# A change to a kernel

A Trainium2 kernel in raw Bass. Each change is traced through the code before it is run; then its result is given, and at the end why.

## The inputs

From the reference program:

~~~python
kernel_name = 'mk_macaron_d1_jaxref_r2_1cf9a4'
~~~

The reference program's inputs, by name, type and shape:

~~~text
L0_attn_x: float32 [4, 2048, 512]
L0_attn_ln_w: float32 [512]
L0_attn_ln_b: float32 [512]
L0_attn_W_in: float32 [2048, 512]
L0_attn_W_conv: float32 [1024, 4]
L0_attn_b_conv: float32 [1024]
L0_attn_W_xproj: float32 [64, 1024]
L0_attn_W_dt: float32 [1024, 32]
L0_attn_b_dt: float32 [1024]
L0_attn_A_log: float32 [1024, 16]
L0_attn_D_skip: float32 [1024]
L0_attn_W_out: float32 [512, 1024]
L0_ffn_W_r: float32 [512, 512]
L0_ffn_W_k: float32 [512, 512]
L0_ffn_W_v: float32 [512, 512]
L0_ffn_mu_r: float32 [512]
L0_ffn_mu_k: float32 [512]
~~~

## The kernel

This version passes the check below. Parts that the changes do not touch are left out, as marked.

~~~python
from contextlib import ExitStack
import concourse.bass as bass
from concourse import mybir
ALU = mybir.AluOpType
ACT = mybir.ActivationFunctionType
F32 = mybir.dt.float32
I32 = mybir.dt.int32
P = 128
T = 128
SEG = T + 1
EPS = 1e-5
RSQRT_GUESS = 1597463007.0
NEWTON = 3
class Marks:
    def __init__(self, sem, names):
        self.sem, self.names = sem, names.split() if isinstance(names, str) else names
        assert len(set(self.names)) == len(self.names)
    def at(self, chunk, name):
        return chunk * len(self.names) + (self.names.index(name) + 1)
def due(value):
    return not isinstance(value, int) or value > 0
def build(nc, x, mu_r, mu_k, w_r, w_k, w_v, ln_w, ln_b, w_in, w_conv, b_conv, w_x, w_dt, b_dt,
          a_log, d_skip, w_out, out):
    BATCHES, L, D = x.shape
    E, NS = a_log.shape
    R = w_dt.shape[0]
    KC = w_conv.shape[1]
    B = 2
    PAIRS = BATCHES // B
    NCH = L // T * PAIRS
    W = B * T
    CT, ET = D // P, E // P
    HT = ET // 2
    TB = W // P
    NSTEP = 2 * NS
    XR = R + 2 * NS
    NEXP, NSTT = NSTEP * HT, NSTEP * TB
    RING = 4
    LAG = 2
    SAVE = 3
    BANKS = 4
    NBG = 2
    NG = NSTEP // NBG
    assert TB == 2 and CT == 4 and HT == 4 and T == P and PAIRS == 2 and R == 32 and NS == 16 and XR == 64
    with ExitStack() as ctx:
        def sb(name, shape, dt=F32):
            return ctx.enter_context(nc.sbuf_tensor(name, shape, dt))
        def ps(name, shape):
            return ctx.enter_context(nc.psum_tensor(name, shape, F32))
        def sem(name):
            return ctx.enter_context(nc.semaphore(name))
        h_rows = ps("h_rows", [P, 2, TB, 512])
        mm = ps("mm", [P, BANKS, 512])
        wr_sb, wk_sb, wv_sb = (sb(n, [P, CT, D]) for n in ("wr_sb", "wk_sb", "wv_sb"))
        win_sb = sb("win_sb", [P, CT, 2 * E])
        wx_sb = sb("wx_sb", [P, ET, XR])
        wdt_sb = sb("wdt_sb", [P, E])
        wout_sb = sb("wout_sb", [P, ET, D])
        ident = sb("ident", [P, P])
# ... lines 60 to 62 left out
        neg_a = sb("neg_a", [P, ET, NS])
# ... lines 64 to 81 left out
        gate = sb("gate", [P, ET, W])
        xdbl = sb("xdbl", [P, W])
        c_rows = sb("c_rows", [P, PAIRS, TB, NS])
        delta = sb("delta", [P, 2, HT, W])
        u = sb("u", [P, 2, HT, W])
        b_all = sb("b_all", [P, 2, NBG, W])
        decay = sb("decay", [P, 2, HT, B, SEG])
        h = sb("h", [P, RING, HT, B, SEG])
        state = sb("state", [P, PAIRS, NSTEP, HT, B])
        y_rows = sb("y_rows", [P, 2, TB, 512])
        b_dram = nc.dram_tensor("b_scratch", (NCH, NS * W), F32).ap()
        v_loaded = sem("v_loaded")
        wk_loaded, wr_loaded, wv_loaded = sem("wk_loaded"), sem("wr_loaded"), sem("wv_loaded")
        win_loaded, wx_loaded = sem("win_loaded"), sem("wx_loaded")
# ... lines 96 to 102 left out
        dbx_done = sem("dbx_done")
        scan_done = sem("scan_done")
        saved = sem("saved")
# ... lines 106 to 119 left out
        taps = [f"c{q}{c}" for q in range(KC - 1) for c in "ab"]
        m_dve = Marks(sem("mamba_dve"), ["st0", "st1", "mv0", "mv1", "in0", "in1", "ln0", "ln1"] + [
            t for do in "t0 t1 s0 s1 t2 t3 s2 s3".split()
            for t in ([q + do[1] for q in taps] if do[0] == "t" else ["silu" + do[1]])])
        m_pool = Marks(sem("mamba_pool"), ["v", "v2"] + newton + ["res"])
        h_pe = Marks(sem("half_pe"), "dt0_0 dt0_1 C sd0_0 sd0_1 dt1_0 dt1_1 sd1_0 sd1_1")
        h_act = Marks(sem("half_act"), "xa0 xb0 xc0 xd0 abs0 exp0 ln0 da0 db0 dc0 dd0 C ya0 yb0 "
                      "xa1 xb1 xc1 xd1 abs1 exp1 ln1 da1 db1 dc1 dd1 ya1 yb1")
        h_dve = Marks(sem("half_dve"), "delta0 delta1")
        h_pool = Marks(sem("half_pool"), "u0 u1")
        z_pe = Marks(sem("gate_pe"), "0 1 2 3")
        z_act = Marks(sem("gate_act"), "0 1 2 3")
        z_dve = Marks(sem("gate_dve"), "0 1 2 3")
        y_pe = Marks(sem("y_pe"), "T0 T1 T2 T3 o0 half1 o1")
        y_dve = Marks(sem("y_dve"), "g0 g1 g2 g3 x0 x1")
        GROUPS = [("f0T0", 1, f_act[0], "xn0"), ("f0T1", 1, f_act[0], "xn1"),
# ... lines 136 to 152 left out
        SLOTS = -(-len(GROUPS) // BANKS) * BANKS
        NUMBER = {g[0]: n for n, g in enumerate(GROUPS)}
        def bank(group):
            return mm[:, NUMBER[group] % BANKS, :]
# ... lines 157 to 168 left out
        def soft(hf):
            return u[:, 0, :, :].rearrange("p e w -> p (e w)") if hf == 0 else \
                ffn_row[1][:, :, :].rearrange("p b d -> p (b d)")
        def mix(i, q):
            return ffn_mix[i if q == 1 else 1 - i]
        def col3(t):
            return t.rearrange("p (b t) -> p b t", b=B)
        def fcol(i, ct, lo):
            return ffn_col[i][:, ct, :].rearrange("p (b s) -> p b s", b=B)[:, :, lo:lo + T]
        def run(body, eng):
            for it in (-2, -1, 0, 1):
                body(it, it % PAIRS)
            with eng.Fori(1, NCH // PAIRS - 1) as turn:
                for pair in range(PAIRS):
                    body(turn * PAIRS + pair, pair)
            for it in (NCH - 2, NCH - 1, NCH, NCH + 1):
                body(it, it % PAIRS)
        def has(it, off):
            return not isinstance(it, int) or 0 <= it + off < NCH
# ... lines 188 to 190 left out
            def rows_of(dram, k, pair, tb):
                return dram[B * pair + tb, bass.ds((k - pair) * (T // PAIRS), T), :]
# ... lines 193 to 227 left out
            def body(it, pair):
                if has(it, -2):
                    sp.wait_ge(f_pool[1].sem, f_pool[1].at(it - 2, "o"))
                    sp.sem_inc(passed_sp, 1)
                    for tb in range(TB):
                        sp.dma_start(rows_of(out, it - 2, pair, tb), xout[:, tb, :]).then_inc(out_stored, 16)
                if has(it, 0):
                    for j in range(2, 11):
                        load_b(it, j)
                if has(it, 2) and has(it, 1):
                    load_x(it + 2, pair)
                if has(it, 0):
                    for j in range(11, NG):
                        load_b(it, j)
                if has(it, 1):
                    sp.wait_ge(m_act.sem, m_act.at(it + 1, "xp"))
                    sp.sem_inc(passed_sp, 1)
                    sp.dma_start(b_dram[bass.ds(it + 1, 1), :].rearrange("o (n w) -> (o n) w", n=NS),
                                 xdbl[R:R + NS, :]).then_inc(b_stored, 16)
                    load_b(it + 1, 0)
                    load_b(it + 1, 1)
# ... lines 249 to 251 left out
        def _(pe):
            pe.wait_ge(init_pool, 3)
            def first(it):
                return isinstance(it, int) and it < 2
# ... lines 256 to 266 left out
            def ffn_turn(it, i, k):
                pe.wait_ge(f_act[i].sem, f_act[i].at(k, "ln1"))
                turn_rows(it, f"f{i}", ffn_row[i], f_pe[i])
# ... lines 270 to 292 left out
            def ffn_v(it, i, k, tb):
                pe.wait_ge(f_act[i].sem, f_act[i].at(k, "sq1"))
                if free := bank_free(it, f"f{i}v{tb}"):
                    pe.wait_ge(*free)
                if first(it):
                    pe.wait_ge(wv_loaded, 16)
                for ct in range(CT):
                    last = pe.matmul(bank(f"f{i}v{tb}"), ffn_col[i][:, ct, tb * P:(tb + 1) * P],
                                     wv_sb[:, ct, :], start=ct == 0, stop=ct == CT - 1)
                last.then_inc(f_pe[i].sem, 1)
            def mamba_turn(it, k):
                pe.wait_ge(m_dve.sem, m_dve.at(k, "in1"))
                turn_rows(it, "m", ffn_row[0], m_pe)
# ... lines 306 to 316 left out
            def xs(it, k, j, pair):
                pe.wait_ge(m_act.sem, m_act.at(k, "xn3"))
                project(it, f"xs{j}", 2 * j * P, m_pe, pair)
            def z(it, j, pair):
                project(it, f"z{j}", E + 2 * j * P, z_pe, pair)
# ... lines 322 to 333 left out
            def turn_c(it, k):
                pe.wait_ge(m_act.sem, m_act.at(k, "xp"))
                if free := bank_free(it, "C"):
                    pe.wait_ge(*free)
                for tb in range(TB):
                    last = pe.transpose(bank("C")[:, tb * P:(tb + 1) * P],
                                        xdbl[:, tb * P:(tb + 1) * P], ident[:, :])
                last.then_inc(h_pe.sem, 1)
            def dt_proj(it, k, hf, j):
                pe.wait_ge(m_act.sem, m_act.at(k, "xp"))
# ... lines 344 to 348 left out
                for c in range(2):
                    et = HT * hf + 2 * j + c
                    last = pe.matmul(o[:, c, :], wdt_sb[:, et * P:(et + 1) * P], xdbl[:, :],
                                     start=True, stop=True)
                last.then_inc(h_pe.sem, 1)
            def turn_skip(it, k, hf, tb):
                pe.wait_ge(h_act.sem, h_act.at(k, f"dd{hf}"))
                if free := bank_free(it, f"sd{hf}_{tb}"):
                    pe.wait_ge(*free)
                for e in range(HT):
                    last = pe.transpose(bank(f"sd{hf}_{tb}")[:, e * P:(e + 1) * P],
                                        ffn_mix[1][:, e, tb * P:(tb + 1) * P], ident[:, :])
                last.then_inc(h_pe.sem, 1)
            def turn_y(it, k, j):
                hf = j // 2
# ... lines 364 to 368 left out
                for c in range(2):
                    e = 2 * (j % 2) + c
                    for tb in range(TB):
                        last = pe.transpose(o[:, c, tb * P:(tb + 1) * P],
                                            y_rows[:, hf, tb, e * P:(e + 1) * P], ident[:, :])
                last.then_inc(y_pe.sem, 1)
            def out_proj(it, k, tb, part):
                if part == 0:
                    pe.wait_ge(y_dve.sem, y_dve.at(k, "g3"))
                    if free := bank_free(it, f"o{tb}"):
                        pe.wait_ge(*free)
                if first(it):
                    pe.wait_ge(wout_loaded, 16)
                gated, half = ((u[:, 1, :, :], 1), (ffn_col[1], 0))[part]
                for e in range(HT):
                    last = pe.matmul(bank(f"o{tb}"), gated[:, e, tb * P:(tb + 1) * P],
                                     wout_sb[:, HT * half + e, :], start=part == 0 and e == 0,
                                     stop=part == 1 and e == HT - 1)
                if part == 1 or tb == 1:
                    last.then_inc(y_pe.sem, 1)
            def turn_h(it, s, tb):
                if tb == 0:
                    if due(count := NSTEP * it + s + 1):
                        pe.wait_ge(scan_done, count)
                if due(count := NSTT * it + TB * (s - 2) + tb + 1):
                    pe.wait_ge(y_added, count)
                for e in range(HT):
                    last = pe.transpose(h_rows[:, s % 2, tb, e * P:(e + 1) * P],
                                        h[:, s % RING, e, tb, 1:SEG], ident[:, :])
                last.then_inc(h_turned, 1)
            def body(it, pair):
                scan, front, back = has(it, 0), has(it, 1), has(it, -1)
                f, b = it + 1, it - 1
                for s in range(NSTEP):
                    if scan:
# ... lines 404 to 417 left out
                    if scan and s in (7, 8):
                        dt_proj(it, it, 1, s - 7)
                    if front and s in (6, 7):
                        ffn_v(it, 0, f, s - 6)
                    if back and 8 <= s < 12:
                        out_proj(it, b, (s - 8) // 2, s % 2)
                    if front and s == 12:
                        mamba_turn(it, f)
                    if scan and s == 12:
                        z(it, 1, pair)
                    if front and s in (14, 15):
                        xs(it, f, s - 14, 1 - pair)
                    if scan and s == 14:
                        turn_skip(it, it, 1, 0)
                        turn_skip(it, it, 1, 1)
# ... lines 433 to 464 left out
        def _(act):
            act.wait_ge(v_loaded, 16 * 9)
            act.activation(neg_a[:, :, :], neg_a[:, :, :], ACT.Exp).then_inc(init_act, 1)
            act.wait_ge(init_act, 1)
            act.activation(neg_a[:, :, :], neg_a[:, :, :], ACT.Copy, scale=-1.0).then_inc(init_act, 1)
            act.wait_ge(init_act, 2)
            act.wait_ge(init_dve, 3)
            act.wait_ge(init_pool, 11)
            def ffn_norm(i, k, scanned=True):
# ... lines 474 to 479 left out
                else:
                    if due(count := f_pool[1].at(k - 1, "o")):
                        act.wait_ge(f_pool[1].sem, count)
                    act.wait_ge(h_dve.sem, h_dve.at(k + 1 if scanned else k, "delta1"))
                for tb in range(TB):
                    act.activation(ffn_row[i][:, tb, :], (xin, xout)[i][:, tb, :], ACT.Identity,
# ... lines 486 to 528 left out
            def ffn_tanh(i, k, tb):
                act.wait_ge(f_pe[i].sem, f_pe[i].at(k, f"r{tb}"))
                act.activation(ffn_row[i][:, tb, :], bank(f"f{i}r{tb}"), ACT.Tanh,
                               scale=0.5).then_inc(f_act[i].sem, 1)
            def ffn_relu2(i, k, j):
                act.wait_ge(f_pe[i].sem, f_pe[i].at(k, f"k{j}"))
                act.wait_ge(f_dve[i].sem, f_dve[i].at(k, "xr3"))
                o = ffn_col[i][:, 2 * j:2 * j + 2, 0:W]
                act.activation(o, bank(f"f{i}k{j}").rearrange("p (c w) -> p c w", c=2),
                               ACT.Relu).then_inc(f_act[i].sem, 1)
                act.wait_ge(f_act[i].sem, f_act[i].at(k, f"rel{j}"))
                act.activation(o, o, ACT.Square, scale=0.5).then_inc(f_act[i].sem, 1)
# ... lines 541 to 575 left out
            def conv_tanh(k, j):
                act.wait_ge(m_dve.sem, m_dve.at(k, f"c2b{j}"))
                if j >= 2:
                    act.wait_ge(m_dve.sem, m_dve.at(k, f"silu{j - 2}"))
                elif due(count := m_dve.at(k - 1, f"silu{j + 2}")):
                    act.wait_ge(m_dve.sem, count)
                act.activation(ffn_row[0][:, j % 2, :], xc2[:, 2 * j:2 * j + 2, :].rearrange("p c w -> p (c w)"),
                               ACT.Tanh, scale=0.5).then_inc(m_act.sem, 1)
# ... lines 584 to 591 left out
            def keep_c(k, pair):
                act.wait_ge(h_pe.sem, h_pe.at(k, "C"))
                if due(count := NSTT * (k - 1)):
                    act.wait_ge(y_added, count)
                act.activation(c_rows[:, pair, :, :],
                               bank("C").rearrange("p (q c) -> p q c", c=P)[:, 0:TB, R + NS:XR],
                               ACT.Copy).then_inc(h_act.sem, 1)
            def softplus_x(k, hf, j):
                if j == 0:
                    if due(count := NEXP * (k - 1) + NEXP // 2 * (hf + 1)):
                        act.wait_ge(decay_done, count)
                act.wait_ge(h_pe.sem, h_pe.at(k, f"dt{hf}_{j}"))
                for e in (2 * j, 2 * j + 1):
                    act.activation(delta[:, hf, e, :], bank(f"dt{hf}_{j}")[:, (e % 2) * W:(e % 2 + 1) * W],
                                   ACT.Identity,
                                   bias=evec[:, 1, HT * hf + e:HT * hf + e + 1]).then_inc(h_act.sem, 1)
            def softplus_exp(k, hf):
                if hf == 0:
                    if due(count := 2 * NSTEP * (k - 1) + NSTEP):
                        act.wait_ge(dbx_done, count)
                else:
                    if due(count := f_pool[1].at(k - 2, "o")):
                        act.wait_ge(f_pool[1].sem, count)
                    if due(count := h_dve.at(k - 1, "delta1")):
                        act.wait_ge(h_dve.sem, count)
                act.wait_ge(h_act.sem, h_act.at(k, f"xd{hf}"))
                act.activation(soft(hf), delta[:, hf, :, :].rearrange("p e w -> p (e w)"),
                               ACT.Abs).then_inc(h_act.sem, 1)
                act.wait_ge(h_act.sem, h_act.at(k, f"abs{hf}"))
                act.activation(soft(hf), soft(hf), ACT.Exp, scale=-1.0).then_inc(h_act.sem, 1)
            def softplus_ln(k, hf):
                act.wait_ge(h_act.sem, h_act.at(k, f"exp{hf}"))
                act.activation(soft(hf), soft(hf), ACT.Ln, bias=1.0).then_inc(h_act.sem, 1)
            def skip_columns(k, hf, fronted=True):
                if hf == 0:
                    act.wait_ge(f_pe[0].sem, f_pe[0].at(k, "r1"))
                    if due(count := f_pe[1].at(k - 2, "k1")):
                        act.wait_ge(f_pe[1].sem, count)
                    if due(count := h_pe.at(k - 1, "sd1_1")):
                        act.wait_ge(h_pe.sem, count)
                else:
                    if fronted:
                        act.wait_ge(f_pe[0].sem, f_pe[0].at(k + 1, "r1"))
                    act.wait_ge(h_pe.sem, h_pe.at(k, "sd0_1"))
                for e in range(HT):
                    et = HT * hf + e
                    act.activation(ffn_mix[1][:, e, :], xc2[:, et, :], ACT.Copy,
                                   scale=evec[:, 3, et:et + 1]).then_inc(h_act.sem, 1)
            def skip_rows(k, hf, tb):
                act.wait_ge(h_pe.sem, h_pe.at(k, f"sd{hf}_{tb}"))
                if due(count := y_pe.at(k - 1, f"T{2 * hf + 1}")):
                    act.wait_ge(y_pe.sem, count)
                act.activation(y_rows[:, hf, tb, :], bank(f"sd{hf}_{tb}"), ACT.Copy).then_inc(h_act.sem, 1)
            def gate_tanh(k, j):
                act.wait_ge(z_pe.sem, z_pe.at(k, f"{j}"))
                if due(count := y_dve.at(k - 1, f"g{j}")):
                    act.wait_ge(y_dve.sem, count)
                act.activation(gate[:, 2 * j:2 * j + 2, :].rearrange("p c w -> p (c w)"), bank(f"z{j}"),
                               ACT.Tanh, scale=0.5).then_inc(z_act.sem, 1)
            def decays(it, s):
                hf, n = divmod(s, NS)
                act.wait_ge(h_dve.sem, h_dve.at(it, f"delta{hf}"))
                if due(count := NSTEP * it + s - 1):
                    act.wait_ge(scan_done, count)
                for e in range(HT):
                    act.activation(decay[:, s % 2, e, :, 1:SEG], col3(delta[:, hf, e, :]), ACT.Exp,
                                   scale=neg_a[:, HT * hf + e, n:n + 1]).then_inc(decay_done, 1)
            def save(it, s, pair):
                if due(count := NSTEP * it + s + 1):
                    act.wait_ge(scan_done, count)
                if due(count := 2 * NSTEP * it + 2 * s + 1):
                    act.wait_ge(dbx_done, count)
                act.activation(state[:, pair, s, :, :], h[:, s % RING, :, :, T], ACT.Copy).then_inc(saved, 1)
            def body(it, pair):
                scan, front, back, ahead = has(it, 0), has(it, 1), has(it, -1), has(it, 2)
                f, b = it + 1, it - 1
                other = (pair + 1) % PAIRS
                for s in range(NSTEP):
                    if scan:
                        decays(it, s)
                    if s < SAVE:
                        if back:
                            save(b, NSTEP - SAVE + s, other)
                    elif scan:
                        save(it, s - SAVE, pair)
                    if back and s == 2:
# ... lines 678 to 686 left out
                            ffn_before(0, f, 0)
                    if scan and s == 4:
                        gate_tanh(it, 0)
                    if front:
                        if s in (4, 5):
                            ffn_relu2(0, f, s - 4)
                        if s in (10, 11):
                            ffn_tanh(0, f, s - 10)
                    if scan:
                        if s == 10:
                            softplus_x(it, 1, 0)
                        if s == 11:
                            softplus_x(it, 1, 1)
                            softplus_exp(it, 1)
                        if s == 11:
                            softplus_ln(it, 1)
                        if s == 13:
                            skip_columns(it, 1, front)
                    if front:
                        if s == 16:
                            mamba_columns(f, other)
                        if s == 17:
                            conv_start(f, 0, other)
# ... lines 710 to 749 left out
                    if front:
                        if s == 30:
                            softplus_ln(f, 0)
                        if s == 31:
                            skip_columns(f, 0)
                            keep_c(f, other)
            run(body, act)
        @block.vector
        def _(dve):
            dve.memset(decay[:, :, :, :, :], 0.0).then_inc(init_dve, 1)
            dve.wait_ge(v_loaded, 16 * 9)
            dve.tensor_scalar(vec[:, 2:4, :], vec[:, 0:2, :], -1.0, 1.0, ALU.mult,
                              ALU.add).then_inc(init_dve, 1)
            dve.tensor_scalar(evec[:, 3, :], evec[:, 2, :], 0.5, None, ALU.mult).then_inc(init_dve, 1)
            dve.wait_ge(init_dve, 3)
            def norm_stats(q, marks, k, src):
                for tb in range(TB):
                    dve.bn_stats(stats[q][:, tb, :], src[:, tb, :]).then_inc(marks.sem, 1)
                for tb in range(TB):
                    dve.wait_ge(marks.sem, marks.at(k, f"st{tb}"))
                    dve.sem_inc(passed_dve, 1)
                    dve.bn_aggr(mv[q][:, tb, :], stats[q][:, tb, :]).then_inc(marks.sem, 1)
            def normalise(q, pool_marks, marks, k, src, dst, r0):
                dve.wait_ge(pool_marks.sem, pool_marks.at(k, f"y{NEWTON - 1}"))
                for tb in range(TB):
                    dve.tensor_scalar(dst[:, tb, :], src[:, tb, :], mv[q][:, tb, 0:1],
                                      rs[q][:, r0 + tb:r0 + tb + 1], ALU.subtract,
                                      ALU.mult).then_inc(marks.sem, 1)
            def ffn_stats(i, k, src):
                if due(count := f_pool[i].at(k - 1, "mean")):
                    dve.wait_ge(f_pool[i].sem, count)
                norm_stats(i, f_dve[i], k, src)
            def ffn_mix_in(i, k, q):
                for ct in range(CT):
                    dve.wait_ge(f_act[i].sem, f_act[i].at(k, f"{'pr' if q == 0 else 'pk'}{ct}"))
                    m = col3(mix(i, q)[:, ct, :])
                    dve.scalar_tensor_tensor(out=m, in0=fcol(i, ct, 1), scalar=vec[:, q, ct:ct + 1],
                                             in1=m, op0=ALU.mult, op1=ALU.add).then_inc(f_dve[i].sem, 1)
            def ffn_gate(i, k, tb):
                dve.wait_ge(f_pe[i].sem, f_pe[i].at(k, f"v{tb}"))
                dve.wait_ge(f_act[i].sem, f_act[i].at(k, f"th{tb}"))
                g = ffn_row[i][:, tb, :]
                dve.scalar_tensor_tensor(out=g, in0=g, scalar=1.0, in1=bank(f"f{i}v{tb}"), op0=ALU.add,
                                         op1=ALU.mult).then_inc(f_dve[i].sem, 1)
            def ffn_add(k, tb):
                dve.wait_ge(f_dve[0].sem, f_dve[0].at(k, f"g{tb}"))
                dve.tensor_tensor(xin[:, tb, :], ffn_row[0][:, tb, :], xin[:, tb, :],
                                  ALU.add).then_inc(f_dve[0].sem, 1)
            def mamba_inner(k):
                normalise(2, m_pool, m_dve, k, xin, ffn_row[0], TB)
            def mamba_outer(k, pair):
                if due(count := y_dve.at(k - 2, "x1")):
                    dve.wait_ge(y_dve.sem, count)
                normalise(2, m_pool, m_dve, k, xin, res[:, pair, :, :], 0)
            def conv_taps(k, j):
                for q in range(KC - 1):
                    for c in range(2):
# ... lines 807 to 812 left out
                        dve.scalar_tensor_tensor(out=o, in0=xs_pad[:, j % 2, c, :, q:q + T],
                                                 scalar=conv_sb[:, et, q:q + 1], in1=o, op0=ALU.mult,
                                                 op1=ALU.add).then_inc(m_dve.sem, 1)
            def conv_silu(k, j):
                dve.wait_ge(m_act.sem, m_act.at(k, f"th{j}"))
                o = xc2[:, 2 * j:2 * j + 2, :].rearrange("p c w -> p (c w)")
                dve.scalar_tensor_tensor(out=o, in0=ffn_row[0][:, j % 2, :], scalar=1.0, in1=o, op0=ALU.add,
                                         op1=ALU.mult).then_inc(m_dve.sem, 1)
            def softplus_sum(k, hf):
                dve.wait_ge(h_act.sem, h_act.at(k, f"ln{hf}"))
                d = delta[:, hf, :, :].rearrange("p e w -> p (e w)")
                dve.scalar_tensor_tensor(out=d, in0=d, scalar=0.0,
                                         in1=soft(hf), op0=ALU.max,
                                         op1=ALU.add).then_inc(h_dve.sem, 1)
            def gate_silu(k, j):
                dve.wait_ge(z_act.sem, z_act.at(k, f"{j}"))
                g = gate[:, 2 * j:2 * j + 2, :].rearrange("p c w -> p (c w)")
                dve.scalar_tensor_tensor(out=g, in0=g, scalar=1.0, in1=bank(f"z{j}"), op0=ALU.add,
                                         op1=ALU.mult).then_inc(z_dve.sem, 1)
            def gate_y(k, j):
                dve.wait_ge(y_pe.sem, y_pe.at(k, f"T{j}"))
# ... lines 834 to 838 left out
                else:
                    if due(count := 2 * NSTEP * (k + 1)):
                        dve.wait_ge(dbx_done, count)
                    o = u[:, 1, 2 * j - HT:2 * j - HT + 2, :]
                dve.tensor_tensor(o, gate[:, 2 * j:2 * j + 2, :],
                                  bank(f"YT{j}").rearrange("p (c w) -> p c w", c=2),
                                  ALU.mult).then_inc(y_dve.sem, 1)
            def out_add(k, tb, pair):
                dve.wait_ge(y_pe.sem, y_pe.at(k, f"o{tb}"))
                dve.wait_ge(m_pool.sem, m_pool.at(k, "res"))
                if due(count := 16 * TB * k):
                    dve.wait_ge(out_stored, count)
                dve.scalar_tensor_tensor(out=xout[:, tb, :], in0=bank(f"o{tb}"), scalar=0.5,
                                         in1=res[:, pair, tb, :], op0=ALU.mult,
                                         op1=ALU.add).then_inc(y_dve.sem, 1)
            def scan(it, s):
                if due(count := 2 * NSTEP * it + 2 * s + 2):
                    dve.wait_ge(dbx_done, count)
                if due(count := NEXP * it + HT * (s + 1)):
                    dve.wait_ge(decay_done, count)
                hs = h[:, s % RING, :, :, :].rearrange("p e b s -> p (e b s)")
                dve.tensor_tensor_scan(hs, decay[:, s % 2, :, :, :].rearrange("p e b s -> p (e b s)"),
                                       hs, 0.0, ALU.mult, ALU.add).then_inc(scan_done, 1)
            def add_y(it, s, tb, pair):
                hf, n = divmod(s, NS)
                if due(count := NSTT * it + TB * s + tb + 1):
                    dve.wait_ge(h_turned, count)
                if n == 0:
                    dve.wait_ge(h_act.sem, h_act.at(it, f"yb{hf}"))
                else:
                    if due(count := NSTT * it + TB * (s - 1) + tb + 1):
                        dve.wait_ge(y_added, count)
                yy = y_rows[:, hf, tb, :]
                dve.scalar_tensor_tensor(out=yy, in0=h_rows[:, s % 2, tb, :],
                                         scalar=c_rows[:, pair, tb, n:n + 1],
                                         in1=yy, op0=ALU.mult, op1=ALU.add).then_inc(y_added, 1)
            def body(it, pair):
                scn, front, back, ahead = has(it, 0), has(it, 1), has(it, -1), has(it, 2)
                f, b = it + 1, it - 1
                other = (pair + 1) % PAIRS
                for s in range(NSTEP):
                    if scn:
                        scan(it, s)
                    for tb in range(TB):
                        if s < LAG:
                            if back:
                                add_y(b, NSTEP - LAG + s, tb, other)
                        elif scn:
                            add_y(it, s - LAG, tb, pair)
                    if back and s == 0:
                        gate_y(b, 0)
# ... lines 890 to 901 left out
                    if back and s == 3:
                        gate_y(b, 2)
                        gate_y(b, 3)
                    if front:
                        if s == 9:
                            ffn_gate(0, f, 0)
                        if s == 9:
                            ffn_gate(0, f, 1)
                            ffn_add(f, 0)
                            ffn_add(f, 1)
                            dve.wait_ge(f_dve[0].sem, f_dve[0].at(f, "o1"))
                            if due(count := m_pool.at(f - 1, "v2")):
                                dve.wait_ge(m_pool.sem, count)
                            norm_stats(2, m_dve, f, xin)
                    if back and s == 11:
                        out_add(b, 0, other)
                    if scn and s == 11:
                        softplus_sum(it, 1)
                    if front and s == 11:
                        mamba_inner(f)
                    if back and s == 13:
                        out_add(b, 1, other)
                    if front and s == 13:
                        mamba_outer(f, other)
                    if back and s == 14:
# ... lines 927 to 953 left out
        def _(pool):
            pool.memset(ident[:, :], 0.0).then_inc(init_pool, 1)
            pool.memset(wdt_sb[:, :], 0.0).then_inc(init_pool, 1)
            pool.wait_ge(init_pool, 1)
            pool.affine_select(out=ident[:, :], in_=ident[:, :], compare_op=ALU.not_equal, fill=1.0,
                               base=0, pattern=[[-1, P]], channel_multiplier=1).then_inc(init_pool, 1)
            pool.memset(xdbl[:, :], 0.0).then_inc(init_pool, 1)
            pool.memset(state[:, :, :, :, :], 0.0).then_inc(init_pool, 1)
            pool.memset(xs_last[:, :, :, :, :], 0.0).then_inc(init_pool, 1)
            for i in range(2):
# ... lines 964 to 969 left out
            pool.affine_select(out=xscale[:, :], in_=xscale[:, :], compare_op=ALU.is_gt, fill=0.5,
                               base=R + NS, pattern=[[0, 1]], channel_multiplier=-1).then_inc(init_pool, 1)
            pool.wait_ge(init_pool, 11)
            def rsqrt(q, marks, k, n):
# ... lines 974 to 976 left out
                pool.tensor_scalar(y.bitcast(I32), v.bitcast(I32), -0.5, RSQRT_GUESS, ALU.mult,
                                   ALU.add).then_inc(marks.sem, 1)
                before = "guess"
                for i in range(NEWTON):
                    pool.wait_ge(marks.sem, marks.at(k, before))
                    pool.tensor_tensor(t, y, y, ALU.mult).then_inc(marks.sem, 1)
                    pool.wait_ge(marks.sem, marks.at(k, f"yy{i}"))
                    pool.tensor_tensor(t, t, v, ALU.mult).then_inc(marks.sem, 1)
                    pool.wait_ge(marks.sem, marks.at(k, f"vyy{i}"))
                    pool.sem_inc(passed_pool, 1)
                    pool.tensor_scalar(t, t, -0.5, 1.5, ALU.mult, ALU.add).then_inc(marks.sem, 1)
                    pool.wait_ge(marks.sem, marks.at(k, f"half{i}"))
                    pool.tensor_tensor(y, y, t, ALU.mult).then_inc(marks.sem, 1)
                    before = f"y{i}"
            def ffn_rstd(i, k):
                if due(count := f_act[i].at(k - 1, "ln1")):
                    pool.wait_ge(f_act[i].sem, count)
                pool.wait_ge(f_dve[i].sem, f_dve[i].at(k, "mv1"))
                pool.sem_inc(passed_pool, 1)
                pool.tensor_scalar(nv[i][:, 0:TB], mv[i][:, :, 1], 1.0, EPS, ALU.mult,
                                   ALU.add).then_inc(f_pool[i].sem, 1)
                rsqrt(i, f_pool[i], k, TB)
                pool.wait_ge(f_pool[i].sem, f_pool[i].at(k, f"y{NEWTON - 1}"))
                pool.tensor_tensor(shift[i][:, :], mv[i][:, :, 0], rs[i][:, 0:TB],
                                   ALU.mult).then_inc(f_pool[i].sem, 1)
                pool.wait_ge(f_pool[i].sem, f_pool[i].at(k, "mean"))
                pool.sem_inc(passed_pool, 1)
                pool.tensor_scalar(shift[i][:, :], shift[i][:, :], -1.0, 0.0, ALU.mult,
                                   ALU.add).then_inc(f_pool[i].sem, 1)
            def ffn_add(k):
                pool.wait_ge(f_dve[1].sem, f_dve[1].at(k, "g1"))
                pool.tensor_tensor(xout[:, :, :], xout[:, :, :], ffn_row[1][:, :, :],
                                   ALU.add).then_inc(f_pool[1].sem, 1)
            def mamba_rstd(k):
                if due(count := m_dve.at(k - 1, "ln1")):
                    pool.wait_ge(m_dve.sem, count)
                pool.wait_ge(m_dve.sem, m_dve.at(k, "mv1"))
                pool.sem_inc(passed_pool, 1)
                pool.tensor_scalar(nv[2][:, 0:TB], mv[2][:, :, 1], 1.0, EPS, ALU.mult,
                                   ALU.add).then_inc(m_pool.sem, 1)
                pool.tensor_scalar(nv[2][:, TB:2 * TB], mv[2][:, :, 1], 1.0 + EPS, EPS * EPS, ALU.mult,
                                   ALU.add).then_inc(m_pool.sem, 1)
                rsqrt(2, m_pool, k, 2 * TB)
            def make_res(k, pair):
                pool.wait_ge(m_dve.sem, m_dve.at(k, "ln1"))
                pool.tensor_tensor(res[:, pair, :, :], res[:, pair, :, :], xin[:, :, :], ALU.add).then_inc(m_pool.sem, 1)
            def make_u(k, hf):
                pool.wait_ge(h_dve.sem, h_dve.at(k, f"delta{hf}"))
                pool.wait_ge(m_dve.sem, m_dve.at(k, "silu3"))
                if hf == 1:
                    if due(count := y_pe.at(k - 1, "half1")):
                        pool.wait_ge(y_pe.sem, count)
                pool.tensor_tensor(u[:, hf, :, :], delta[:, hf, :, :], xc2[:, HT * hf:HT * (hf + 1), :],
                                   ALU.mult).then_inc(h_pool.sem, 1)
            def products(it, s, pair):
                hf, n = divmod(s, NS)
                if due(count := NSTT * it + TB * (s - RING + 1)):
                    pool.wait_ge(h_turned, count)
                    pool.sem_inc(passed_pool, 1)
                if due(count := NSTEP * it + s - RING + 1):
                    pool.wait_ge(saved, count)
                    pool.sem_inc(passed_pool, 1)
                pool.tensor_copy(h[:, s % RING, :, :, 0], state[:, pair, s, :, :]).then_inc(dbx_done, 1)
                j = s // NBG
                if s % NBG == 0:
                    pool.wait_ge(b_loaded[j % 2], it * (16 * NG // 2) + 16 * (j // 2 + 1))
                if n == 0:
                    pool.wait_ge(h_pool.sem, h_pool.at(it, f"u{hf}"))
                bb = b_all[:, j % 2, s % NBG, :].rearrange("p (b t) -> p b t", b=B)
                pool.tensor_tensor(h[:, s % RING, :, :, 1:SEG],
                                   u[:, hf, :, :].rearrange("p e (b t) -> p e b t", b=B),
                                   bb.unsqueeze(1).broadcast_to([P, HT, B, T]),
                                   ALU.mult).then_inc(dbx_done, 1)
            def body(it, pair):
                scn, front, back, ahead = has(it, 0), has(it, 1), has(it, -1), has(it, 2)
                f, b = it + 1, it - 1
                for s in range(NSTEP):
                    if scn:
                        products(it, s, pair)
                    if has(it, -2) and s == 2:
                        ffn_add(it - 2)
                    if front and s == 11:
                        mamba_rstd(f)
                    if scn and s == 15:
                        make_u(it, 1)
                    if back and s == 17:
                        ffn_rstd(1, b)
                    if front and s == 18:
                        make_res(f, (pair + 1) % PAIRS)
                    if ahead and s == 27:
                        ffn_rstd(0, it + 2)
                    if front and s == 31:
                        make_u(f, 0)
            run(body, pool)
def kernel(L0_attn_x, L0_attn_ln_w, L0_attn_ln_b, L0_attn_W_in, L0_attn_W_conv, L0_attn_b_conv,
           L0_attn_W_xproj, L0_attn_W_dt, L0_attn_b_dt, L0_attn_A_log, L0_attn_D_skip, L0_attn_W_out,
           L0_ffn_W_r, L0_ffn_W_k, L0_ffn_W_v, L0_ffn_mu_r, L0_ffn_mu_k):
    import numpy as np
    import concourse.bacc as bacc
    from concourse.bass_utils import run_bass_kernel_spmd
    def by_tile(v):
        return np.asarray(v).reshape(-1, P).T
    arrays = {
        "x": L0_attn_x, "mu_r": by_tile(L0_ffn_mu_r), "mu_k": by_tile(L0_ffn_mu_k),
        "w_r": np.asarray(L0_ffn_W_r).T, "w_k": np.asarray(L0_ffn_W_k).T,
        "w_v": np.asarray(L0_ffn_W_v).T, "ln_w": by_tile(L0_attn_ln_w), "ln_b": by_tile(L0_attn_ln_b),
        "w_in": np.asarray(L0_attn_W_in).T, "w_conv": L0_attn_W_conv, "b_conv": by_tile(L0_attn_b_conv),
        "w_x": np.asarray(L0_attn_W_xproj).T, "w_dt": np.asarray(L0_attn_W_dt).T,
        "b_dt": by_tile(L0_attn_b_dt), "a_log": L0_attn_A_log, "d_skip": by_tile(L0_attn_D_skip),
        "w_out": np.asarray(L0_attn_W_out).T,
    }
    arrays = {f"in_{n}": np.ascontiguousarray(a) for n, a in arrays.items()}
    nc = bacc.Bacc("TRN2", target_bir_lowering=False, num_devices=1)
    args = [nc.dram_tensor(n, a.shape, mybir.dt.from_np(a.dtype), kind="ExternalInput").ap()
            for n, a in arrays.items()]
    out = nc.dram_tensor("out_0", tuple(L0_attn_x.shape), F32, kind="ExternalOutput").ap()
    build(nc, *args, out)
    r = run_bass_kernel_spmd(nc, [arrays], core_ids=[0])
    return r.results[0]["out_0"]
~~~

## The check

Each version is built for the chip and then run in the instruction-level simulator with its race detector on. The run must end, and the outputs must be finite and agree with the reference within bounds. A version can fail by a data race, a semaphore race, a deadlock, NaN or inf, wrong values, a read of memory that it has not written, or a refusal by the build. The simulator fills memory that was never written with NaN and refuses most reads of bytes that still belong to an earlier tile.

## Change 1, to the kernel above

~~~diff
--- before.py
+++ after.py
@@ -38,6 +38,7 @@
     RING = 4
     LAG = 2
     SAVE = 3
+    DBANKS = 2
     BANKS = 4
     NBG = 2
     NG = NSTEP // NBG
@@ -49,7 +50,8 @@
             return ctx.enter_context(nc.psum_tensor(name, shape, F32))
         def sem(name):
             return ctx.enter_context(nc.semaphore(name))
-        h_rows = ps("h_rows", [P, 2, TB, 512])
+        h_rows = ps("h_rows", [P, TB, 512])
+        decay = ps("decay", [P, DBANKS, 2, B, T])
         mm = ps("mm", [P, BANKS, 512])
         wr_sb, wk_sb, wv_sb = (sb(n, [P, CT, D]) for n in ("wr_sb", "wk_sb", "wv_sb"))
         win_sb = sb("win_sb", [P, CT, 2 * E])
@@ -85,8 +87,8 @@
         delta = sb("delta", [P, 2, HT, W])
         u = sb("u", [P, 2, HT, W])
         b_all = sb("b_all", [P, 2, NBG, W])
-        decay = sb("decay", [P, 2, HT, B, SEG])
-        h = sb("h", [P, RING, HT, B, SEG])
+        h = sb("h", [P, RING, HT, B, T])
+        carry = sb("carry", [P, 2, NS, HT, B])
         state = sb("state", [P, PAIRS, NSTEP, HT, B])
         y_rows = sb("y_rows", [P, 2, TB, 512])
         b_dram = nc.dram_tensor("b_scratch", (NCH, NS * W), F32).ap()
@@ -123,10 +125,10 @@
             for t in ([q + do[1] for q in taps] if do[0] == "t" else ["silu" + do[1]])])
         m_pool = Marks(sem("mamba_pool"), ["v", "v2"] + newton + ["res"])
         h_pe = Marks(sem("half_pe"), "dt0_0 dt0_1 C sd0_0 sd0_1 dt1_0 dt1_1 sd1_0 sd1_1")
-        h_act = Marks(sem("half_act"), "xa0 xb0 xc0 xd0 abs0 exp0 ln0 da0 db0 dc0 dd0 C ya0 yb0 "
-                      "xa1 xb1 xc1 xd1 abs1 exp1 ln1 da1 db1 dc1 dd1 ya1 yb1")
+        h_act = Marks(sem("half_act"), "xa0 xb0 xc0 xd0 abs0 exp0 ln0 da0 db0 dc0 dd0 C a00 ya0 yb0 "
+                      "xa1 xb1 xc1 xd1 abs1 exp1 ln1 a01 da1 db1 dc1 dd1 ya1 yb1")
         h_dve = Marks(sem("half_dve"), "delta0 delta1")
-        h_pool = Marks(sem("half_pool"), "u0 u1")
+        h_pool = Marks(sem("half_pool"), "xa0 u0 carry0 xa1 u1 carry1")
         z_pe = Marks(sem("gate_pe"), "0 1 2 3")
         z_act = Marks(sem("gate_act"), "0 1 2 3")
         z_dve = Marks(sem("gate_dve"), "0 1 2 3")
@@ -388,13 +390,13 @@
                     last.then_inc(y_pe.sem, 1)
             def turn_h(it, s, tb):
                 if tb == 0:
-                    if due(count := NSTEP * it + s + 1):
+                    if due(count := 2 * (NSTEP * it + s + 1)):
                         pe.wait_ge(scan_done, count)
-                if due(count := NSTT * it + TB * (s - 2) + tb + 1):
+                if due(count := NSTT * it + TB * (s - 1) + tb + 1):
                     pe.wait_ge(y_added, count)
                 for e in range(HT):
-                    last = pe.transpose(h_rows[:, s % 2, tb, e * P:(e + 1) * P],
-                                        h[:, s % RING, e, tb, 1:SEG], ident[:, :])
+                    last = pe.transpose(h_rows[:, tb, e * P:(e + 1) * P],
+                                        h[:, s % RING, e, tb, :], ident[:, :])
                 last.then_inc(h_turned, 1)
             def body(it, pair):
                 scan, front, back = has(it, 0), has(it, 1), has(it, -1)
@@ -648,27 +650,32 @@
                     act.wait_ge(y_dve.sem, count)
                 act.activation(gate[:, 2 * j:2 * j + 2, :].rearrange("p c w -> p (c w)"), bank(f"z{j}"),
                                ACT.Tanh, scale=0.5).then_inc(z_act.sem, 1)
-            def decays(it, s):
+            def first_decay(k, hf):
+                act.wait_ge(h_pool.sem, h_pool.at(k, f"xa{hf}"))
+                c = carry[:, hf, :, :, :].rearrange("p n e b -> p (n e b)")
+                act.activation(c, c, ACT.Exp).then_inc(h_act.sem, 1)
+            def decays(it, s, j):
                 hf, n = divmod(s, NS)
-                act.wait_ge(h_dve.sem, h_dve.at(it, f"delta{hf}"))
-                if due(count := NSTEP * it + s - 1):
+                q = 2 * s + j
+                if j == 0:
+                    act.wait_ge(h_dve.sem, h_dve.at(it, f"delta{hf}"))
+                if due(count := 2 * NSTEP * it + q - DBANKS + 1):
                     act.wait_ge(scan_done, count)
-                for e in range(HT):
-                    act.activation(decay[:, s % 2, e, :, 1:SEG], col3(delta[:, hf, e, :]), ACT.Exp,
+                for e in (2 * j, 2 * j + 1):
+                    act.activation(decay[:, q % DBANKS, e % 2, :, 1:T], col3(delta[:, hf, e, :])[:, :, 1:T], ACT.Exp,
                                    scale=neg_a[:, HT * hf + e, n:n + 1]).then_inc(decay_done, 1)
             def save(it, s, pair):
-                if due(count := NSTEP * it + s + 1):
+                if due(count := 2 * (NSTEP * it + s + 1)):
                     act.wait_ge(scan_done, count)
-                if due(count := 2 * NSTEP * it + 2 * s + 1):
-                    act.wait_ge(dbx_done, count)
-                act.activation(state[:, pair, s, :, :], h[:, s % RING, :, :, T], ACT.Copy).then_inc(saved, 1)
+                act.activation(state[:, pair, s, :, :], h[:, s % RING, :, :, T - 1], ACT.Copy).then_inc(saved, 1)
             def body(it, pair):
                 scan, front, back, ahead = has(it, 0), has(it, 1), has(it, -1), has(it, 2)
                 f, b = it + 1, it - 1
                 other = (pair + 1) % PAIRS
                 for s in range(NSTEP):
                     if scan:
-                        decays(it, s)
+                        decays(it, s, 0)
+                        decays(it, s, 1)
                     if s < SAVE:
                         if back:
                             save(b, NSTEP - SAVE + s, other)
@@ -700,6 +707,8 @@
                             softplus_exp(it, 1)
                         if s == 11:
                             softplus_ln(it, 1)
+                        if s == 13:
+                            first_decay(it, 1)
                         if s == 13:
                             skip_columns(it, 1, front)
                     if front:
@@ -753,6 +762,7 @@
                         if s == 31:
                             skip_columns(f, 0)
                             keep_c(f, other)
+                            first_decay(f, 0)
             run(body, act)
         @block.vector
         def _(dve):
@@ -851,13 +861,15 @@
                 dve.scalar_tensor_tensor(out=xout[:, tb, :], in0=bank(f"o{tb}"), scalar=0.5,
                                          in1=res[:, pair, tb, :], op0=ALU.mult,
                                          op1=ALU.add).then_inc(y_dve.sem, 1)
-            def scan(it, s):
-                if due(count := 2 * NSTEP * it + 2 * s + 2):
-                    dve.wait_ge(dbx_done, count)
-                if due(count := NEXP * it + HT * (s + 1)):
+            def scan(it, s, j):
+                q = 2 * s + j
+                if j == 0:
+                    if due(count := 2 * NSTEP * it + 2 * s + 2):
+                        dve.wait_ge(dbx_done, count)
+                if due(count := NEXP * it + 2 * (q + 1)):
                     dve.wait_ge(decay_done, count)
-                hs = h[:, s % RING, :, :, :].rearrange("p e b s -> p (e b s)")
-                dve.tensor_tensor_scan(hs, decay[:, s % 2, :, :, :].rearrange("p e b s -> p (e b s)"),
+                hs = h[:, s % RING, 2 * j:2 * j + 2, :, :].rearrange("p e b t -> p (e b t)")
+                dve.tensor_tensor_scan(hs, decay[:, q % DBANKS, :, :, :].rearrange("p e b t -> p (e b t)"),
                                        hs, 0.0, ALU.mult, ALU.add).then_inc(scan_done, 1)
             def add_y(it, s, tb, pair):
                 hf, n = divmod(s, NS)
@@ -869,7 +881,7 @@
                     if due(count := NSTT * it + TB * (s - 1) + tb + 1):
                         dve.wait_ge(y_added, count)
                 yy = y_rows[:, hf, tb, :]
-                dve.scalar_tensor_tensor(out=yy, in0=h_rows[:, s % 2, tb, :],
+                dve.scalar_tensor_tensor(out=yy, in0=h_rows[:, tb, :],
                                          scalar=c_rows[:, pair, tb, n:n + 1],
                                          in1=yy, op0=ALU.mult, op1=ALU.add).then_inc(y_added, 1)
             def body(it, pair):
@@ -877,9 +889,9 @@
                 f, b = it + 1, it - 1
                 other = (pair + 1) % PAIRS
                 for s in range(NSTEP):
-                    if scn:
-                        scan(it, s)
                     for tb in range(TB):
+                        if scn:
+                            scan(it, s, tb)
                         if s < LAG:
                             if back:
                                 add_y(b, NSTEP - LAG + s, tb, other)
@@ -1020,8 +1032,22 @@
             def make_res(k, pair):
                 pool.wait_ge(m_dve.sem, m_dve.at(k, "ln1"))
                 pool.tensor_tensor(res[:, pair, :, :], res[:, pair, :, :], xin[:, :, :], ALU.add).then_inc(m_pool.sem, 1)
+            def first_delta(k, hf):
+                pool.wait_ge(h_dve.sem, h_dve.at(k, f"delta{hf}"))
+                d0 = delta[:, hf, :, :].rearrange("p e (b t) -> p e b t", b=B)[:, :, :, 0]
+                pool.tensor_tensor(carry[:, hf, :, :, :],
+                                   neg_a[:, HT * hf:HT * (hf + 1), :].rearrange("p e n -> p n e")
+                                   .unsqueeze(3).broadcast_to([P, NS, HT, B]),
+                                   d0.unsqueeze(1).broadcast_to([P, NS, HT, B]),
+                                   ALU.mult).then_inc(h_pool.sem, 1)
+            def first_state(k, hf, pair):
+                pool.wait_ge(h_act.sem, h_act.at(k, f"a0{hf}"))
+                if due(count := NSTEP * (k - 2) + NS * (hf + 1)):
+                    pool.wait_ge(saved, count)
+                pool.tensor_tensor(carry[:, hf, :, :, :], carry[:, hf, :, :, :],
+                                   state[:, pair, NS * hf:NS * (hf + 1), :, :],
+                                   ALU.mult).then_inc(h_pool.sem, 1)
             def make_u(k, hf):
-                pool.wait_ge(h_dve.sem, h_dve.at(k, f"delta{hf}"))
                 pool.wait_ge(m_dve.sem, m_dve.at(k, "silu3"))
                 if hf == 1:
                     if due(count := y_pe.at(k - 1, "half1")):
@@ -1036,17 +1062,19 @@
                 if due(count := NSTEP * it + s - RING + 1):
                     pool.wait_ge(saved, count)
                     pool.sem_inc(passed_pool, 1)
-                pool.tensor_copy(h[:, s % RING, :, :, 0], state[:, pair, s, :, :]).then_inc(dbx_done, 1)
                 j = s // NBG
                 if s % NBG == 0:
                     pool.wait_ge(b_loaded[j % 2], it * (16 * NG // 2) + 16 * (j // 2 + 1))
                 if n == 0:
-                    pool.wait_ge(h_pool.sem, h_pool.at(it, f"u{hf}"))
+                    pool.wait_ge(h_pool.sem, h_pool.at(it, f"carry{hf}"))
                 bb = b_all[:, j % 2, s % NBG, :].rearrange("p (b t) -> p b t", b=B)
-                pool.tensor_tensor(h[:, s % RING, :, :, 1:SEG],
+                pool.tensor_tensor(h[:, s % RING, :, :, :],
                                    u[:, hf, :, :].rearrange("p e (b t) -> p e b t", b=B),
                                    bb.unsqueeze(1).broadcast_to([P, HT, B, T]),
                                    ALU.mult).then_inc(dbx_done, 1)
+                pool.wait_ge(dbx_done, 2 * NSTEP * it + 2 * s + 1)
+                first = h[:, s % RING, :, :, 0]
+                pool.tensor_tensor(first, first, carry[:, hf, n, :, :], ALU.add).then_inc(dbx_done, 1)
             def body(it, pair):
                 scn, front, back, ahead = has(it, 0), has(it, 1), has(it, -1), has(it, 2)
                 f, b = it + 1, it - 1
@@ -1057,16 +1085,22 @@
                         ffn_add(it - 2)
                     if front and s == 11:
                         mamba_rstd(f)
+                    if scn and s == 12:
+                        first_delta(it, 1)
                     if scn and s == 15:
                         make_u(it, 1)
+                        first_state(it, 1, pair)
                     if back and s == 17:
                         ffn_rstd(1, b)
                     if front and s == 18:
                         make_res(f, (pair + 1) % PAIRS)
                     if ahead and s == 27:
                         ffn_rstd(0, it + 2)
+                    if front and s == 29:
+                        first_delta(f, 0)
                     if front and s == 31:
                         make_u(f, 0)
+                        first_state(f, 0, 1 - pair)
             run(body, pool)
 def kernel(L0_attn_x, L0_attn_ln_w, L0_attn_ln_b, L0_attn_W_in, L0_attn_W_conv, L0_attn_b_conv,
            L0_attn_W_xproj, L0_attn_W_dt, L0_attn_b_dt, L0_attn_A_log, L0_attn_D_skip, L0_attn_W_out,
~~~

### Trace

1. Hunks in order.
 - `DBANKS = 2`.
 - `h_rows` shrinks to [P, TB, 512], and `decay` moves to PSUM as [P, 2, 2, B, T].
 - `h` loses its lead column, and `carry` [P, 2, NS, HT, B] is new.
 - `h_act` gains `a00` and `a01`. `h_pool` becomes "xa0 u0 carry0 xa1 u1 carry1".
 - `turn_h` gets doubled `scan_done` counts and a `y_added` wait one step later.
 - `first_decay` is added, `decays` splits in two, and `save` loses its `dbx_done` wait.
 - `scan` splits in two and interleaves with `add_y`.
 - Pool gains `first_delta` and `first_state`. `make_u` loses its delta wait. `products` replaces the state copy with an add onto column 0.

2. Does PSUM hold it? `h_rows` is 2·512·4 = 4096 bytes, two banks. `decay` is 2·2·2·128·4 = 4096 bytes, two banks. `mm` is four banks. The sum is 8 banks, exactly full. Each q slot of `decay` is 2·2·128·4 = 2048 bytes, one whole bank. SBUF gives back 8256 bytes of `decay` and 128 of `h`, and spends 1024 on `carry`.

3. Operand rules. ScalarE writes fp32 `decay` in PSUM, and VectorE memsets and reads it. The scan has one PSUM input and one SBUF input, while the Trainium skill's PSUM page allows VectorE at most one tensor input from PSUM. Pool touches `carry`, `neg_a`, `delta`, `state`, `h`, `u` and `b_all`, all SBUF. The product over [P, NS, HT, B] has three free dims.

4. Is column 0 of `decay` defined? `dve.memset(decay[:, :, :, :, :], 0.0)` covers both banks, and ACT waits `init_dve` 3 before any activation that writes `decay`. Later activations write `1:T` only, so column 0 stays 0 and every segment restarts from `h[..., 0]`. That element must be u·b plus exp(a·delta0)·state. `first_delta` forms a·delta0, `first_decay` takes Exp, `first_state` multiplies by `state`, and `products` adds it. The arithmetic is the same recurrence, and `save` reads `T - 1`, now the last column.

5. `decay` bank ordering. For it=0, q=0 and 1, counts -1 and 0 are skipped. q=2 waits `scan_done` 1, the scan of q=0. q=63 waits 62, which is q=61. The scan of q waits 2(q+1): q=0 needs 2, q=63 needs 128 = NEXP. The counts match, so ACT never writes the bank that the scan reads.

6. `h_rows` banks. `turn_h(s, tb)` waits `NSTT * it + TB * (s - 1) + tb + 1`, which is completion of `add_y(s-1, tb)`. At s=0 of it=1 that is 64-2+tb+1 = 63 or 64, the adds of step 31. PE may write bank 0 while VectorE reads bank 1; those are different banks. Bank reuse is covered.

7. Ring `h`. Pool still waits `h_turned` for s-4 and `saved` for s-4. Both scans are behind `2 * (NSTEP * it + s + 1)` for `turn_h` and `save`. The second scan of a step has no dbx wait of its own, but VectorE passed it at j=0. `dbx_done` is still two per step: product to 2s+1, then `pool.wait_ge(dbx_done, 2 * NSTEP * it + 2 * s + 1)`, then the add to 2s+2. The read after write on Pool is therefore waited.

8. Removed waits. `save` lost its `dbx_done` count guarding the state read. Now `first_state` reads state before `carry`, `products(it, s)` follows on Pool, its dbx precedes the scan, and the scan precedes the save. That chain closes it. `make_u` lost delta, but `first_delta` of the same half waits for it earlier on Pool; step 29 precedes 31 and 12 precedes 15.

9. State freshness: `first_state(k, hf)` waits `NSTEP * (k - 2) + NS * (hf + 1)`. For k=2, hf=0 this is 16, the saves of chunk 0's lower half; hf=1 needs 32. Parity `1 - pair` for f is right. Chunks 0 and 1 use the zeroed state.

10. Mark order. Pool increments xa0 at 29, u0 and carry0 at 31, xa1 at 12, u1 and carry1 at 15, as named. ACT: `ln1` at 11, then `a01` at 13 before `skip_columns`. `C` comes before `a00`, at the end of step 31. The sites of ya0 and yb0 are partly left out.

11. Does Pool read `neg_a` before ACT has negated it? `first_delta` waits `delta`, whose VectorE sum waits `ln`, which ACT issues after `act.wait_ge(init_act, 2)`. Ordered. `carry` is rewritten for f at 29, after its last reader at s=15 on the same engine; Pool's own `dbx_done` waits in the later `products` cover that reader.

12. Can upper-half waits lock up? Pool step 12 has already issued products 12 when it waits for delta1. VectorE sums at step 11, after ACT step 11, which needs scan (10,1) only. ACT step 13 needs scan (12,1), already fed. Pool step 15 then gets a01. No cycle.

13. Lower half: Pool step 29 now waits for delta0 before products 30. ACT issues `softplus_ln(f, 0)` at step 30, after `decays(30, 1)`, q=61, which needs scan (29,1). Products 29 are already issued, so ACT reaches it. The VectorE call `softplus_sum(f, 0)` lies in the omitted lines. Were it placed after scan(30), VectorE would need products 30 and a cycle would close; before scan(29) finishes, the tighter ACT wait would close one too. At step 29, after its scans, it runs. The printed lines do not fix the place.

14. PE tail: `turn_h(it, 31, 0)` now needs `add_y(30, 0)`, in the next body's step 0 after scan (next, 0, 0). That scan needs carry0, then a00, then `keep_c`, then PE's `C`. If `turn_c` is issued before `turn_h(31)` the chain is open; that call is also omitted. Other printed PE work, such as `ffn_v` at 6 and 7 for VectorE step 9 and `out_proj` at 9 and 11 for steps 11 and 13, leaves enough distance.

15. Fill and drain. At it=-1 no scan work runs: `first_delta(0, 0)` has no products in its way, and carry0 for chunk 0 is formed before body 0. At it=NCH, VectorE performs the last adds without scans, so `turn_h` of step 31 is released.

16. Weighing. Data, counts, banks and mark orders all close on printed lines. The riskiest new access is the scan's read of PSUM `decay` against ACT's next write, closed by `2 * NSTEP * it + q - DBANKS + 1`. What remains is a possible slot cycle around steps 29 to 31, which depends on unseen call sites and is not shown by any printed line. The forecast is a pass, with deadlock the main alternative.

Verdict before the run: it passes the check (chance of passing: 66 in 100).

### Result

The version deadlocked.

~~~text
DeadlockException: Deadlock detected!
simulate(): machine quiescent with 20 timeline(s) still parked — deadlock:
  core 0 I-1006: parked on SemWait { wait: SyncWait { sync_type: semaphore, id: 127, ant_name: Some("ffn0_act"), wait_mode: sem_ge_imm, wait_value: Some(40), wait_reg: None }, receive_overhead_ns: 12 }
  core 0 I-105: parked on SemWait { wait: SyncWait { sync_type: semaphore, id: 120, ant_name: Some("dbx_done"), wait_mode: sem_ge_imm, wait_value: Some(28), wait_reg: None }, receive_overhead_ns: 0 }
  core 0 I-13735: parked on SemWait { wait: SyncWait { sync_type: semaphore, id: 135, ant_name: Some("mamba_dve"), wait_mode: sem_ge_imm, wait_value: Some(40), wait_reg: None }, receive_overhead_ns: 8 }
  core 0 I-5661: parked on SemWait { wait: SyncWait { sync_type: semaphore, id: 121, ant_name: Some("scan_done"), wait_mode: sem_ge_imm, wait_value: Some(21), wait_reg: None }, receive_overhead_ns: 8 }
[cut]
~~~

## Trying a fix

In the uncut part of the message, `scan_done` 21 fits only `decays(0, 11, 0)`: q = 22 and 22 - 2 + 1 = 21, the first scan of step 10. ACT stands there, before its step 11 `ffn_tanh`. VectorE in step 9 has finished scans 0 to 9, so 20, and calls `ffn_gate(0, f, 1)`, which needs that tanh; `ffn0_act` 40 is likely its `th1`. `mamba_dve` 40 is likely Pool's wait for chunk 1's `mv1`, produced after the gate. `dbx_done` 28 is likely a load of B queued behind the stall. Before, `NSTEP * it + s - 1` asked for 10 scans, all of steps 0 to 9; the two half-step banks cost a step of lead. The second gate must follow scan 10. Step 10 supplies that and still feeds Pool's step 11; gate 0 needs only ACT step 10 and may stay.

~~~diff
--- before.py
+++ after.py
@@ -918,5 +918,5 @@
                         if s == 9:
                             ffn_gate(0, f, 0)
-                        if s == 9:
+                        if s == 10:
                             ffn_gate(0, f, 1)
                             ffn_add(f, 0)
~~~

VectorE now issues both scans of step 10 before it waits for the second tanh, so `scan_done` reaches 22, and ACT's two decays of step 11 need 21 and 22. The mark order is unchanged, and Pool waits for `mv1` only after products 11. The later release of the `v1` bank is a small risk. The larger one is a similar slot cycle at left-out calls, at steps 17 to 31 or in PE's tighter `turn_h`, which this deadlock would have hidden. Chance of passing: 57 in 100.

The patched version passed the check.

The pass confirms that moving the second gate, with the adds and `norm_stats` behind it, from step 9 to step 10 is enough by itself. It cures the fault: those VectorE calls now come one step later, and change 1 stays whole. The readings of `ffn0_act` 40 and `dbx_done` 28 rest on left-out lines. That the second gate "must follow scan 10" holds only while `ffn_tanh` stays behind the decays of ACT step 11. Putting it ahead of those decays is another possible place to mend. The patched version was not run on a chip.

## Why change 1 failed

On two FIFO engines, an instruction may wait only for work that the other engine can issue without first passing that wait. The order comes from the code's waits and the Trainium skill's PSUM page: ScalarE and VectorE queues are strict FIFO. Before the change, the two slots of `decay` each held a whole step, so ACT could enter step 11 with VectorE still at step 9. After it, ACT's first decay of step 11 needs a scan of step 10, while VectorE in step 9 waits for a tanh that ACT issues behind that decay. A chip would therefore hang too; not run there.

The trace in hindsight. Step 12 went wrong. It wrote that ACT step 11 "needs scan (10,1) only" and closed with "No cycle". The count was right: q = 23 waits for 22 scans. What was assumed is that VectorE reaches step 10 without needing ACT step 11. The printed `if s == 9:` before `ffn_gate(0, f, 1)`, its wait on `th{tb}`, and `if s in (10, 11):` before `ffn_tanh` show the opposite.

Step 5 recounted the new wait only for bank safety and never set it beside the old one, `NSTEP * it + s - 1`. Step 14 named VectorE step 9 only as a partner of PE's `ffn_v` and did not visit its ACT wait.

Step 16 ranked deadlock second but placed it around steps 29 to 31, as a cycle that no printed line shows. The cycle that closed, at VectorE step 9 and ACT step 11, stands in printed lines. The patched version passed with the calls of those steps as change 1 left them.

To carry over. When a double buffer shared by two FIFO engines is made finer, so that the producer may run less far ahead, compare the old and new reuse counts at every step. Then check each place where the consumer engine waits, directly or through another engine, for work that the producer issues behind one of those reuse waits.
